# Re-timing the issue order of a fused decoder kernel: row loads and norms, softmax-sum steps in self-attention, and the end of each cross-attention group

A Trainium2 kernel in raw Bass, reviewed for correctness before it was run.

## The reference

~~~python
import numpy as np
import jax
import jax.numpy as jnp
def _softmax(x, axis=-1):
    return jax.nn.softmax(x, axis=axis)
def _gelu(x):
    return jax.nn.gelu(x, approximate=True)
def _silu(x):
    return jax.nn.silu(x)
def _sigmoid(x):
    return jax.nn.sigmoid(x)
def _layernorm(x, axis=-1, eps=1e-05):
    m = jnp.mean(x, axis=axis, keepdims=True)
    v = jnp.var(x, axis=axis, keepdims=True)
    return (x - m) / jnp.sqrt(v + eps)
def _scatter_add(tgt, idx, src, axis=0):
    return tgt.at[idx].add(src)
def _segment_sum(src, seg, n):
    return jax.ops.segment_sum(src, seg, n)
kernel_name = 'mk_decoder_preln_d1_seqx_r4_9330de'
def setup_inputs(seed: int=0):
    np.random.seed(seed)
    _w = jnp.asarray
    def _rec_inputs():
        import jax
        import jax.numpy as jnp
        _rk = jax.random.key(seed)
        x = -0.0003929 + 0.9999 * jax.random.normal(jax.random.fold_in(_rk, 1), (8, 256, 1024), jnp.float32)
        _lenS = 256 - jax.random.randint(jax.random.fold_in(_rk, 7), (8,), 0, max(1, 256 // 4) + 1, jnp.int32)
        _lenS2 = 256 - jax.random.randint(jax.random.fold_in(_rk, 8), (8,), 0, max(1, 256 // 4) + 1, jnp.int32)
        _ctx_4096P = jax.random.normal(jax.random.fold_in(_rk, 11), (8, 16, 1024), jnp.float32)
        _ctx_4096c = jax.random.dirichlet(jax.random.fold_in(_rk, 511), 0.3 * jnp.ones((16,), jnp.float32), (8, 256))
        _ctx_4096t = jnp.einsum('bsk,bkd->bsd', _ctx_4096c, _ctx_4096P)
        _ctx_4096t = _ctx_4096t * jax.lax.rsqrt(jnp.mean(jnp.square(_ctx_4096t)) + 1e-12) * 0.953939
        ctx_4096 = 2.81802e-05 + 1.00001 * (_ctx_4096t + 0.3 * jax.random.normal(jax.random.fold_in(_rk, 611), (8, 256, 1024), jnp.float32))
        return (x, ctx_4096)
    x, ctx_4096 = _rec_inputs()
    def _L0_attn_setup():
        import jax, jax.numpy as jnp
        import numpy as np
        HIDDEN = 1024
        N_HEADS = 32
        N_KV_HEADS = 8
        HEAD_DIM = HIDDEN // N_HEADS
        N_REP = N_HEADS // N_KV_HEADS
        KV_DIM = N_KV_HEADS * HEAD_DIM
        def _kaiming_uniform(key, out_f, in_f):
            bound = 1.0 / np.sqrt(in_f)
            return jax.random.uniform(key, (out_f, in_f), jnp.float32, -bound, bound)
        def bitnet_linear(x, weight, scale_param):
            s = jnp.maximum(jnp.mean(jnp.abs(weight), axis=1), 1e-08)
            binary_w = jnp.sign(weight / s[:, None])
            y = jnp.einsum('bsi,oi->bso', x, binary_w)
            y = y * (s * scale_param)[None, None, :]
            return jnp.nan_to_num(y, nan=0.0, posinf=1000000.0, neginf=-1000000.0)
        key = jax.random.key(seed)
        ks = jax.random.split(key, 5)
        return {'hidden_states': jax.random.normal(ks[0], (1, 512, HIDDEN), jnp.float32), 'q_weight': _kaiming_uniform(ks[1], HIDDEN, HIDDEN), 'q_scale': jnp.ones((HIDDEN,), jnp.float32), 'k_weight': _kaiming_uniform(ks[2], KV_DIM, HIDDEN), 'k_scale': jnp.ones((KV_DIM,), jnp.float32), 'v_weight': _kaiming_uniform(ks[3], KV_DIM, HIDDEN), 'v_scale': jnp.ones((KV_DIM,), jnp.float32), 'o_weight': _kaiming_uniform(ks[4], HIDDEN, HIDDEN), 'o_scale': jnp.ones((HIDDEN,), jnp.float32)}
    _L0_attn_all = _L0_attn_setup()
    _L0_attn_in = {k: v for k, v in _L0_attn_all.items() if k in ('q_weight', 'q_scale', 'k_weight', 'k_scale', 'v_weight', 'v_scale', 'o_weight', 'o_scale')}
    del _L0_attn_all
    def _L0_xattn_setup():
        import jax, jax.numpy as jnp
        import numpy as np
        B, N, NKV = (2, 512, 512)
        E = 1024
        H = 16
        HD = E // H
        LQ = E // 8
        LKV = E // 16
        key = jax.random.key(seed)
        ks = jax.random.split(key, 6)
        Q = jax.random.normal(ks[0], (B, N, E), dtype=jnp.float32)
        K = jax.random.normal(ks[1], (B, NKV, E), dtype=jnp.float32)
        Wq_d = jax.random.normal(ks[2], (E, LQ), dtype=jnp.float32) / np.sqrt(E)
        W_qk = jax.random.normal(ks[3], (LQ, H * LKV), dtype=jnp.float32) / np.sqrt(LQ)
        Wkv_d = jax.random.normal(ks[4], (E, LKV), dtype=jnp.float32) / np.sqrt(E)
        Wv_u = jax.random.normal(ks[5], (LKV, H * HD), dtype=jnp.float32) / np.sqrt(LKV)
        return {'Q': Q, 'K': K, 'Wq_d': Wq_d, 'W_qk': W_qk, 'Wkv_d': Wkv_d, 'Wv_u': Wv_u}
    _L0_xattn_all = _L0_xattn_setup()
    _L0_xattn_in = {k: v for k, v in _L0_xattn_all.items() if k in ('Wq_d', 'W_qk', 'Wkv_d', 'Wv_u')}
    del _L0_xattn_all
    def _L0_ffn_setup():
        import jax, jax.numpy as jnp
        import numpy as np
        HIDDEN = 1024
        INTER = 2752
        RANK = 256
        B, S = (2, 512)
        key = jax.random.key(seed)
        ks = jax.random.split(key, 7)
        sc = 0.02
        return {'x': jax.random.normal(ks[0], (B, S, HIDDEN), dtype=jnp.float32), 'U1': jax.random.normal(ks[1], (HIDDEN, RANK), dtype=jnp.float32) * sc, 'V1': jax.random.normal(ks[2], (RANK, 2 * INTER), dtype=jnp.float32) * sc, 'U2': jax.random.normal(ks[3], (INTER, RANK), dtype=jnp.float32) * sc, 'V2': jax.random.normal(ks[4], (RANK, HIDDEN), dtype=jnp.float32) * sc, 'b1': jax.random.normal(ks[5], (2 * INTER,), dtype=jnp.float32) * sc, 'b2': jax.random.normal(ks[6], (HIDDEN,), dtype=jnp.float32) * sc}
    _L0_ffn_all = _L0_ffn_setup()
    _L0_ffn_in = {k: v for k, v in _L0_ffn_all.items() if k in ('U1', 'V1', 'U2', 'V2', 'b1', 'b2')}
    del _L0_ffn_all
    return {'x': x, 'ctx_4096': ctx_4096, 'L0_attn_q_weight': _L0_attn_in['q_weight'], 'L0_attn_q_scale': _L0_attn_in['q_scale'], 'L0_attn_k_weight': _L0_attn_in['k_weight'], 'L0_attn_k_scale': _L0_attn_in['k_scale'], 'L0_attn_v_weight': _L0_attn_in['v_weight'], 'L0_attn_v_scale': _L0_attn_in['v_scale'], 'L0_attn_o_weight': _L0_attn_in['o_weight'], 'L0_attn_o_scale': _L0_attn_in['o_scale'], 'L0_xattn_Wq_d': _L0_xattn_in['Wq_d'], 'L0_xattn_W_qk': _L0_xattn_in['W_qk'], 'L0_xattn_Wkv_d': _L0_xattn_in['Wkv_d'], 'L0_xattn_Wv_u': _L0_xattn_in['Wv_u'], 'L0_ffn_U1': _L0_ffn_in['U1'], 'L0_ffn_V1': _L0_ffn_in['V1'], 'L0_ffn_U2': _L0_ffn_in['U2'], 'L0_ffn_V2': _L0_ffn_in['V2'], 'L0_ffn_b1': _L0_ffn_in['b1'], 'L0_ffn_b2': _L0_ffn_in['b2']}
def reference(x, ctx_4096, L0_attn_q_weight, L0_attn_q_scale, L0_attn_k_weight, L0_attn_k_scale, L0_attn_v_weight, L0_attn_v_scale, L0_attn_o_weight, L0_attn_o_scale, L0_xattn_Wq_d, L0_xattn_W_qk, L0_xattn_Wkv_d, L0_xattn_Wv_u, L0_ffn_U1, L0_ffn_V1, L0_ffn_U2, L0_ffn_V2, L0_ffn_b1, L0_ffn_b2):
    import jax
    import jax.numpy as jnp
    def _L0_attn_ref(hidden_states, q_weight, q_scale, k_weight, k_scale, v_weight, v_scale, o_weight, o_scale):
        import jax, jax.numpy as jnp
        import numpy as np
        HIDDEN = 1024
        N_HEADS = 32
        N_KV_HEADS = 8
        HEAD_DIM = HIDDEN // N_HEADS
        N_REP = N_HEADS // N_KV_HEADS
        KV_DIM = N_KV_HEADS * HEAD_DIM
        def _kaiming_uniform(key, out_f, in_f):
            bound = 1.0 / np.sqrt(in_f)
            return jax.random.uniform(key, (out_f, in_f), jnp.float32, -bound, bound)
        def bitnet_linear(x, weight, scale_param):
            s = jnp.maximum(jnp.mean(jnp.abs(weight), axis=1), 1e-08)
            binary_w = jnp.sign(weight / s[:, None])
            y = jnp.einsum('bsi,oi->bso', x, binary_w)
            y = y * (s * scale_param)[None, None, :]
            return jnp.nan_to_num(y, nan=0.0, posinf=1000000.0, neginf=-1000000.0)
        b, s, _ = hidden_states.shape
        q = bitnet_linear(hidden_states, q_weight, q_scale)
        k = bitnet_linear(hidden_states, k_weight, k_scale)
        v = bitnet_linear(hidden_states, v_weight, v_scale)
        q = q.reshape(b, s, N_HEADS, HEAD_DIM).transpose(0, 2, 1, 3)
        k = k.reshape(b, s, N_KV_HEADS, HEAD_DIM).transpose(0, 2, 1, 3)
        v = v.reshape(b, s, N_KV_HEADS, HEAD_DIM).transpose(0, 2, 1, 3)
        k = jnp.repeat(k, N_REP, axis=1)
        v = jnp.repeat(v, N_REP, axis=1)
        scores = jnp.einsum('bhqd,bhkd->bhqk', q, k) / np.sqrt(HEAD_DIM)
        attn = jax.nn.softmax(scores, axis=-1)
        out = jnp.einsum('bhqk,bhkd->bhqd', attn, v)
        out = out.transpose(0, 2, 1, 3).reshape(b, s, HIDDEN)
        return bitnet_linear(out, o_weight, o_scale)
    def _L0_xattn_ref(Q, K, Wq_d, W_qk, Wkv_d, Wv_u):
        import jax, jax.numpy as jnp
        import numpy as np
        B, N, NKV = (2, 512, 512)
        E = 1024
        H = 16
        HD = E // H
        LQ = E // 8
        LKV = E // 16
        b, n, _ = Q.shape
        nkv = K.shape[1]
        C_q = Q @ Wq_d
        C_kv = K @ Wkv_d
        CqWqk = (C_q @ W_qk).reshape(b, n, H, LKV)
        scores = jnp.einsum('bnhl,bkl->bhnk', CqWqk, C_kv) / jnp.sqrt(jnp.asarray(LKV, dtype=Q.dtype))
        attn = jax.nn.softmax(scores, axis=-1)
        V_up = (C_kv @ Wv_u).reshape(b, nkv, H, HD)
        out = jnp.einsum('bhnk,bkhd->bnhd', attn, V_up)
        return out.reshape(b, n, H * HD)
    def _L0_ffn_ref(x, U1, V1, U2, V2, b1, b2):
        import jax, jax.numpy as jnp
        import numpy as np
        HIDDEN = 1024
        INTER = 2752
        RANK = 256
        B, S = (2, 512)
        P = jnp.einsum('bsh,hr->bsr', x, U1)
        H = jnp.einsum('bsr,rf->bsf', P, V1) + b1
        gate, up = (H[..., :INTER], H[..., INTER:])
        act = jax.nn.silu(gate) * up
        Z = jnp.einsum('bsi,ir->bsr', act, U2)
        out = jnp.einsum('bsr,rh->bsh', Z, V2) + b2
        return out
    x = x + _L0_attn_ref(_layernorm(x, axis=-1), L0_attn_q_weight, L0_attn_q_scale, L0_attn_k_weight, L0_attn_k_scale, L0_attn_v_weight, L0_attn_v_scale, L0_attn_o_weight, L0_attn_o_scale)
    x = x + _L0_xattn_ref(_layernorm(x, axis=-1), ctx_4096, L0_xattn_Wq_d, L0_xattn_W_qk, L0_xattn_Wkv_d, L0_xattn_Wv_u)
    x = x + _L0_ffn_ref(_layernorm(x, axis=-1), L0_ffn_U1, L0_ffn_V1, L0_ffn_U2, L0_ffn_V2, L0_ffn_b1, L0_ffn_b2)
    return x
_drawn_inputs = setup_inputs
def setup_inputs(seed=0):
    import zlib
    import numpy as np
    out = dict(_drawn_inputs(seed))
    spreads = {'L0_attn_q_scale': (1.0, 0.2),
     'L0_attn_k_scale': (1.0, 0.2),
     'L0_attn_v_scale': (1.0, 0.2),
     'L0_attn_o_scale': (1.0, 0.2)}
    factors = {}
    for name, (base, spread) in spreads.items():
        noise = np.random.default_rng([zlib.crc32(name.encode()), seed]).standard_normal(out[name].shape)
        drawn = base * np.exp(spread * noise) if base else spread * noise
        out[name] = jnp.asarray(drawn.astype(out[name].dtype))
    for name, factor in factors.items():
        out[name] = (out[name] * factor).astype(out[name].dtype)
    return out
~~~

## The kernel before

This version passed the check below.

Parts that the change does not touch are left out, as marked.

~~~python
from contextlib import ExitStack
import concourse.bass as bass
from concourse import mybir
F32 = mybir.dt.float32
F32R = mybir.dt.float32r
F16 = mybir.dt.float16
ALU = mybir.AluOpType
ACT = mybir.ActivationFunctionType
AX = mybir.AxisListType
BATCH, SEQ, D = 8, 256, 1024
P = 128
TOK = BATCH * SEQ
KB = D // P
GT = 512
NG = TOK // GT
TILES = GT // P
GB = GT // SEQ
QT = SEQ // P
HEADS, KV_HEADS = 32, 8
HD = D // HEADS
REP = HEADS // KV_HEADS
KVD = KV_HEADS * HD
KT = KVD // P
UH = GB * REP
HP = REP // 2
SUB = 3 * HD
XH, XD = 16, 64
XPAIRS = XH // 2
LQ = 128
XUH = GB * 2
INTER, RANK = 2752, 256
RB = RANK // P
FB = (INTER + P - 1) // P
FLAST = INTER - (FB - 1) * P
CB = 4
CHUNKS = (FB + CB - 1) // CB
LN_EPS = 1e-5
SIGN_EPS = 1e-8
PASSES = ((0, 0), (0, 1), (1, 0))
TILE_AT = [*range(FB - 2), FB - 1, FB - 2]
AHEAD = 3
DOWN_BLOCKS = 4
VUP_LEAD = 3
LEAD = 2 * UH
TURN_SLOTS = (34, 35, 36, 37, 42, 43, 44, 45)
LAST_TURN_SLOTS = (34, 35, 36, 37, 40, 42, 43, 44)
Q_STACKS = 4
GROUP_HEADS = KV_HEADS * UH
SELF_UNITS = NG * KV_HEADS
SELF_HEADS = SELF_UNITS * UH
ON_SCALAR = (1, 3, 5, 7)
PT_RING, FOLD_RING = 8, 4
QB, VB, OB = KB, KB + KT, KB + 2 * KT
NSC = OB + KB
def attention_order(first, heads, side, lead, fill):
    order = []
    for n in range(AHEAD):
        if n + 1 == AHEAD:
            order += lead[0]
        order.append(("score", first + n))
    order.append(("exp", first))
    for piece in lead[1:]:
        order += piece
    rest, finish = [], []
    for n in range(heads + 1):
        if n + AHEAD < heads:
            order.append(("score", first + n + AHEAD))
        if n < heads:
            if n + 1 == heads:
                order += rest + fill
                rest = []
            order.append(("flip", first + n))
            if n + 1 < heads:
                order.append(("exp", first + n + 1))
            if finish and finish[0][0][0] == "xcopy":
                order += rest + finish.pop(0)
                rest = []
            order.append(("evac", first + n))
        order += rest
        rest = []
        for piece in side.get(n, []):
            order.append(piece[0])
            rest += piece[1:]
        if finish and n % XUH != 1 and n + 2 != heads:
            piece = finish.pop(0)
            order += piece[:1]
            rest += piece[1:]
        if n >= 1:
            m = n - 1
            if m % XUH == XUH - 1:
                unit = (first + m) // XUH
                values = [("values", GB * unit + b) for b in range(GB)] + [("xend", unit)]
                finish += [[("xcopy", unit)], [("xfin", unit), ("xfin_out", unit)]]
                if n < heads:
                    order += values
    return order + rest, values, finish
def self_order():
    turn = lambda ph, g, m, h: [("turn", ph, g, m, h), ("split", ph, g, m, h)]
    whole_turn = lambda m: turn("x", 0, m, 0) + turn("x", 0, m, 1)
    flip_sign = lambda i: [("sturn", i), ("sevac", i)]
    signs = lambda i: [("abs", i), ("sign", i)]
    row = lambda m: ("load", "x", 0, m)
    norm = lambda m: ("norm", "x", 0, m)
    q_parts = lambda g, tq: [[("q", g, tq, c)] + ([("q_out", g, tq)] if c == KB - 1 else []) for c in range(KB)]
    key = lambda g, kt: [("k", g, kt), ("k_out", g, kt)]
    value = lambda g, i: [("v", g, i), ("v_out", g, i)]
    o_parts = lambda g, i: [[("o", g, i, 0)], [("o", g, i, 1), ("o_out", g, i)]]
    top = lambda U: [("top", U), ("top_out", U)]
    score = lambda g, i: ("pre", g * GROUP_HEADS + i)
    inside = lambda parts, extra: [p for c, part in enumerate(parts) for p in part + extra.get(c, [])]
    order = [("ones",), row(0), row(1), ("scales_load",), ("wload", QB), row(2), row(3), norm(0), norm(1)]
    order += [("scales",), ("scales_out",)] + signs(QB) + [("wload", 0), norm(2)] + whole_turn(0) + [norm(3)] + flip_sign(QB)
    order += whole_turn(1) + whole_turn(2) + [("wload", VB)] + signs(0) + whole_turn(3)
    order += [("wload", VB + 1), ("wload", 1)] + flip_sign(0) + signs(VB) + key(0, 0) + [("wload", 2)]
# ... lines 115 to 117 left out
    order += [("wload", 4), ("v_out", 0, 1)]
    order += inside([part + [score(0, c)] for c, part in enumerate(q_parts(0, 1))],
                    {1: flip_sign(2), 3: signs(QB + 1), 6: flip_sign(QB + 1)}) + [("wload", 5)]
    order += inside(q_parts(0, 2), {1: signs(3), 3: top(0), 6: flip_sign(3)}) + signs(4) + [("wload", OB)]
    order += key(0, 1)
    order += inside([part + [score(0, UH + c)] for c, part in enumerate(q_parts(0, 3))], {4: flip_sign(4)})
    order.append(("two_banks",))
    for g in range(NG):
        side = {}
        def put(i, *piece, side=side):
            side.setdefault(i, []).extend(piece)
        if g:
            for i in range(2 * TILES - 4, 2 * TILES):
                for part in o_parts(g - 1, i):
                    put(2 * (i - 4), *part)
        for tq in range(4, KB):
            for c, part in enumerate(q_parts(g, tq)):
                put((tq - 4) * UH + 2 + c, *part)
        if g == 0:
            for tq, at in ((5, 1), (6, 9), (7, 17)):
                put(at, *signs(tq))
                put(at + 4, *flip_sign(tq))
                if tq < 7:
                    put(at + 1, ("wload", tq + 1))
            for i, at in enumerate((3, 13, 21, 41, 44, 48, 52, 56)):
                put(at, ("abs", OB + i))
                put(at + 1, ("sign", OB + i))
                put(at + 3, *flip_sign(OB + i))
            for i, at in ((1, 6), (2, 14), (3, 36), (4, 38), (5, 42), (6, 46), (7, 49)):
                put(at, ("wload", OB + i))
            for i, at in ((0, 51), (1, 60)):
                put(at, ("diag_o", i))
                put(at + 1, ("row_o", i))
                put(at + 2, ("row_o_out", i))
        if g + 1 < NG:
            for m, at in enumerate((8, 16, 24, 31) if g else (15, 20, 24, 31)):
                put(at, ("load", "x", g + 1, m))
                put(at + (5 if m < 3 else 9), ("norm", "x", g + 1, m))
            for m in range(TILES):
                for h in range(2):
                    put(TURN_SLOTS[2 * m + h], *turn("x", g + 1, m, h))
            chunks = [part for tq in range(3) for part in q_parts(g + 1, tq)]
            for c, part in enumerate(chunks):
                put(47 + c * 17 // len(chunks), *part)
        put(55, ("o_load", g, 0))
        if g + 1 < NG:
            put(57, ("o_load", g, 1))
        else:
            put(7, ("raw_load", 1))
            for m, at in enumerate((12, 16, 20, 36)):
                put(at, ("load", "c", 0, m))
            put(45, ("raw_split", 1))
            for m in range(TILES):
                for h in range(2):
                    put(LAST_TURN_SLOTS[2 * m + h], *turn("c", 0, m, h))
            for m, (at, norm_at) in enumerate(((38, 48), (43, 50), (45, 51), (47, 52))):
                put(at, ("load", "y", 0, m))
                put(norm_at, ("norm", "y", 0, m))
                put(norm_at + 4, ("bias", "y", 0, m))
                put(norm_at + 5, ("apply", "y", 0, m))
            for c in range(KB):
                put(47 + c, ("lowkv", 0, c))
            put(47 + KB - 1, ("lowkv_out", 0))
            for m in range(TILES):
                for h in range(2):
                    put(56 + 2 * m + h, *turn("y", 0, m, h))
            for i, at in ((0, 58), (2, 60), (3, 62)):
                put(at, ("raw_load", i))
        late = []
        ends = {}
        for i in range(GROUP_HEADS + 12):
            step = []
            if i < GROUP_HEADS:
                step.append(("tile", g * GROUP_HEADS + i))
            if i + LEAD < GROUP_HEADS:
                step.append(score(g, i + LEAD))
            if i % UH == 1 and i // UH + 1 < KV_HEADS:
                step += top(g * KV_HEADS + i // UH + 1)
            if g + 1 == NG and i in ends and i >= 7 * UH:
                step.append(ends.pop(i))
            step += side.get(i, [])
            s = (g * GROUP_HEADS + i - 5) // 4
            if i >= 5 and (i - 5) % 4 == 0 and i - 5 < GROUP_HEADS + 4:
                if i >= 9:
                    step.append(("sums", s - 1))
                    if (s - 1) % GB:
                        for k, piece in ((1, "sum_turn"), (4, "recip_turn"), (5, "finish")):
                            ends[i + k] = (piece, (s - 1) // GB)
                if i - 5 < GROUP_HEADS:
                    step += [("mix", s)] + ([("mix_out", s // GB)] if s % GB else [])
            if i in ends:
                step.append(ends[i])
            if i < GROUP_HEADS:
                order += step
            elif step:
                late.append(step)
        if g + 1 < NG:
            n = g + 1
            order += key(n, 0) + late[0] + late[1] + key(n, 1) + late[2] + late[3]
            order += value(n, 0) + late[4] + value(n, 1) + late[5]
            stream = [part for i in range(4) for part in o_parts(g, i)]
            for c in range(UH):
                order += [score(n, 2 * c), score(n, 2 * c + 1)] + stream[c]
                if c == 3:
                    order += top(n * KV_HEADS) + [("o_load", g, 2)]
            order.append(("o_load", g, 3))
            for part in q_parts(n, 3):
                order += part
        else:
            order += [("raw_split", 0)] + late[0] + late[1] + [("o_load", g, 1), ("load", "y", 1, 0)] + o_parts(g, 0)[0]
            order += late[2] + late[3] + late[4] + [("lowq", 0), ("lowq_out", 0), ("raw_split", 2), ("load", "y", 1, 1)] + late[5]
            order += o_parts(g, 0)[1]
            for i in range(1, 2 * TILES):
                for part in o_parts(g, i):
                    order += part
                if i in (1, 3):
                    order.append(("o_load", g, i // 2 + 2))
                if i == 2:
                    order += [("raw_split", 3), ("load", "y", 1, 2)]
                if i == 5:
                    order.append(("norm", "y", 1, 0))
                if i in (3, 4):
                    order += [("xq", 0, i - 3), ("xq_out", 0, i - 3)]
    return order
def z_turn(g, i):
    return [("turn", "z", g, i // 2, i % 2), ("split", "z", g, i // 2, i % 2)]
def down_piece(g, r, kb):
    n = DOWN_BLOCKS if g else DOWN_BLOCKS // 2
    return [("down", g, r, kb)] + ([("down_out", g, r)] if kb + n == KB else [])
def cross_order():
    tile = lambda g, t: ("y", g, t) if t < TILES else ("c", g, t - TILES)
    load = lambda g, t: ("load", *tile(g, t))
    turn = lambda g, t, h: [("turn", *tile(g, t), h), ("split", *tile(g, t), h)]
    whole = lambda *piece: [piece, (piece[0] + "_out", *piece[1:])]
    order = [("xg_load", 0, j) for j in range(XPAIRS)]
    vups = [whole("vup", 0, i) for i in range(VUP_LEAD + 1)]
    for g in range(NG):
        if g:
            low = [[("lowkv", g, c)] for c in range(KB)]
            order += sum(low[0:3], []) + whole("xq", g, 0) + sum(low[3:6], []) + whole("xq", g, 1)
            order += sum(low[6:8], []) + [("lowkv_out", g)] + values
            vups = [whole("vup", g, i) for i in range(VUP_LEAD + 1)]
            vups[0] += finish[0]
            vups[VUP_LEAD - 1] += finish[1]
        order += sum(vups, [])
        side = {}
        for j in range(XPAIRS):
            if g + 1 < NG:
                side[j * XUH] = [whole("xq", g, j + 2)] if j + 2 < XPAIRS else []
                if j + 1 < TILES:
                    side[j * XUH].append([("norm", "y", g + 1, j + 1)])
                side[j * XUH + 1] = [turn(g + 1, j, 0)]
                side[j * XUH + 3] = [turn(g + 1, j, 1)] if j + 1 < XPAIRS else []
                if j + 3 < 2 * TILES:
                    side[j * XUH + 3].append([load(g + 1, j + 3)])
            elif j + 2 < XPAIRS:
                side[j * XUH] = [whole("xq", g, j + 2)]
        lead = [whole("vup", g, i) for i in range(VUP_LEAD + 1, 2 * TILES)]
        side.setdefault(0, []).insert(0, lead[-1][1:])
        lead[-1] = lead[-1][:1]
        if g + 2 < NG:
            for j in range(3):
                side[(5 + j) * XUH + 3].append([load(g + 2, j)])
        if g + 2 == NG:
            for j in range(3):
                side[(5 + j) * XUH + 3].append([("load", "z", 0, j)])
        if g + 1 == NG:
            side.setdefault(0, []).append([("load", "z", 0, TILES - 1)])
            for j in range(TILES):
                if j + 1 < TILES:
                    side[j * XUH].append([("norm", "z", 0, j + 1)])
                side.setdefault(j * XUH + 1, []).append(z_turn(0, 2 * j))
                side.setdefault(j * XUH + 3, []).append(z_turn(0, 2 * j + 1))
            side.setdefault(3, []).append([("b1_load",)])
            side.setdefault(19, []).append([("b2_load",)])
            side.setdefault(22, []).append([("b1",), ("b1_out",)])
            for i, at in enumerate((11, 15)):
                side.setdefault(at, []).append([("u1_load", i)])
                side.setdefault(at + 7, []).append([("u1_split", i)])
                side.setdefault(at + 9, []).append([("u1_rest", i)])
            for c in range(2):
                side.setdefault(23 + 4 * c, []).append([("iw_load", c)])
        if g + 1 < NG:
            first_norm = ("norm", "y", g + 2, 0) if g + 2 < NG else ("norm", "z", 0, 0)
            fill = turn(g + 1, XPAIRS - 1, 1) + [("lowq", g + 1), first_norm, ("lowq_out", g + 1)]
        else:
            fill = down_piece(0, 0, 0) + down_piece(0, 0, 2)
        body, values, finish = attention_order(g * XPAIRS * XUH, XPAIRS * XUH, side, lead, fill)
        order += body
    order += values + finish[0] + [("iw", 0, 0), ("iw", 0, 1)] + down_piece(0, 0, 4) + finish[1]
    return order + down_piece(0, 0, 6) + [("phase", 3)]
def ffn_order():
    order = sum([down_piece(0, 1, kb) for kb in range(0, KB, DOWN_BLOCKS // 2)], [])
    for g in range(NG):
        plan = {f: [] for f in range(FB)}
        if g:
            for i in range(2 * TILES if g + 1 < NG else TILES):
                plan[i + 2].append([("y", g - 1, i), ("y_bias", g - 1, i), ("y_out", g - 1, i)])
                if i in (1, 3):
                    plan[i + 3].append([("y_load", g - 1, i // 2 + 2)])
        if g + 1 < NG:
            for i, f in enumerate((5, 6, 7, 11)):
                plan[f].append([("load", "z", g + 1, i)])
                plan[f + 1].append([("norm", "z", g + 1, i)])
            for i in range(2 * TILES):
                plan[i + 9].append(z_turn(g + 1, i))
            for i in range(2 * RB):
                plan[i + 17].append(down_piece(g + 1, i // 2, i % 2 * DOWN_BLOCKS))
        if g == 0:
            for c in range(2, CHUNKS):
                plan[CB * (c - 2)].insert(0, [("iw_load", c)])
            for i in range(RB):
                plan[3 + CB * i].append([("v2_load", i)])
        if g + 1 < NG:
            plan[FB - 2].append([("y_load", g, 0)])
            plan[FB - 1].append([("y_load", g, 1)])
# ... lines 334 to 341 left out
        for f in range(FB):
            order.append(("dw", g, f))
            if f + 2 < FB:
                order.append(("iw", g, f + 2))
            elif g + 1 < NG:
                order.append(("iw", g + 1, f + 2 - FB))
            order.append(("gu", g, f))
            order += [piece[0] for piece in plan[f]]
            if f:
                order.append(("z", g, f - 1))
            elif g:
                order += [("z", g - 1, FB - 1), ("z_out", g - 1)]
            for piece in plan[f]:
                order += piece[1:]
    last = NG - 1
    order += [("y", last - 1, 4), ("y", last - 1, 5), ("z", last, FB - 1), ("y_out", last - 1, 4), ("y_out", last - 1, 5)]
# ... lines 358 to 364 left out
ORDER = self_order() + [("phase", 2)] + cross_order() + ffn_order()
BANKED = {"scales": "scales_out", "sturn": "sevac", "turn": "split", "row_v": "row_v_out", "row_o": "row_o_out",
          "k": "k_out", "v": "v_out", "q": "q_out", "top": "top_out", "o": "o_out", "lowq": "lowq_out",
          "lowkv": "lowkv_out", "xq": "xq_out", "vup": "vup_out", "xfin": "xfin_out", "b1": "b1_out",
          "down": "down_out", "y": "y_out"}
CHUNKED = ("q", "o", "down", "lowkv")
def bank_uses():
    free, count, out, kept = [(b, None) for b in range(4)], [0] * 4, {}, {}
    back = {v: k for k, v in BANKED.items()}
    for step in ORDER:
        if step[0] in ("vup", "vup_out") and step[2] < VUP_LEAD:
            continue
        if step[0] in BANKED and not (step[0] in CHUNKED and step[-1]):
# ... lines 378 to 387 left out
def ordinals(*kinds):
    return {step: i for i, step in enumerate(s for s in ORDER if s[0] in kinds)}
def row_buffers():
    out, before, last, count = {}, {}, {}, {"xin": 0, "xres": 0}
# ... lines 392 to 410 left out
BANK_USE, LENT = bank_uses()
ROWS, ROWS_BEFORE = row_buffers()
SPLIT = ordinals("split")
NORM = ordinals("norm")
BN_OF = {}
# ... lines 416 to 418 left out
APPLIED_APART = [("y", 0, m) for m in range(TILES)]
POOL_NORM = {s: i for i, s in enumerate(s for s in NORM if s[1:] not in APPLIED_APART)}
SIGN = ordinals("sign")
EVAC_SIGN = ordinals("sevac")
STACK = ordinals("k_out", "q_out")
XSTACK = ordinals("xq_out")
Y_BIAS = ordinals("y_bias")
AFTER_STACK = ({("load", "x", g, m) for g in range(1, NG) for m in range(TILES)}
               | {("load", "c", 0, m) for m in range(TILES)}
               | {("wload", OB + i) for i in range(1, KB)} | {("wload", i) for i in (2, 3, 4, 5, QB + 1)})
STORES = {}
for _step in ORDER:
    if _step[0] in ("o_load", "y_load"):
        _ring, _b, _ = ROWS[_step]
        if _ring == "xres":
            STORES[_step] = sum(ROWS[s][1] == _b for s in STORES if ROWS[s][0] == "xres") + 1
class Port:
    def __init__(self, eng):
# ... lines 437 to 443 left out
def build_program(nc, x, ctx_in, wq, qs, wk, ks, wv, vs, wo, os_, wq_d, w_qk, wkv_d, wv_u,
                  u1, v1, u2, v2, b1, b2, out):
    ctx = ExitStack()
    def sb(name, shape, dt, where=ctx):
        return where.enter_context(nc.sbuf_tensor(name, shape, dt))
    def semaphore(name):
        return ctx.enter_context(nc.semaphore(name))
    x1 = nc.dram_tensor("x1_scratch", [TOK, D], F32, kind="Internal").ap()
    x2 = nc.dram_tensor("x2_scratch", [TOK, D], F32, kind="Internal").ap()
# ... lines 453 to 481 left out
    OT = [sb("attnT_hi", [P, KB, GT], F16, mem), sb("attnT_lo", [P, KB, GT], F16, mem)]
# ... lines 483 to 494 left out
    PT = wide[0:PT_RING]
# ... lines 496 to 534 left out
    bank = [ctx.enter_context(nc.psum_tensor(f"bank{i}", [P, GT], F32)) for i in range(8)]
# ... lines 536 to 548 left out
    sem = {n: semaphore(n) for n in names}
    proj_full = [semaphore(f"proj{i}_full") for i in range(4)]
    evacuated = [semaphore(f"turned{i}_evacuated") for i in range(2)]
    landed = {"xin": [semaphore(f"xin{i}_landed") for i in range(3)],
              "xres": [semaphore(f"x_res{i}_landed") for i in range(2)]}
    stored = [semaphore(f"x_res{i}_stored") for i in range(2)]
    top_stacked = [semaphore(f"top_rows{i}_stacked") for i in range(2)]
    stacked = [semaphore(f"hi_lo{i}_stacked") for i in range(2)]
    xstacked = [semaphore(f"xhi_lo{i}_stacked") for i in range(2)]
    xg_landed = [semaphore(f"x_group{j}_landed") for j in range(XPAIRS)]
    x2_stored = [semaphore(f"x2_stored{j}") for j in range(XPAIRS)]
    iw_landed = [semaphore(f"inner_weights{c}_landed") for c in range(CHUNKS)]
    last_stored = [semaphore(f"last_out_stored{m}") for m in range(TILES)]
    def bank_of(*out_step):
        if out_step[0] == "vup_out" and out_step[2] < VUP_LEAD:
            _, g, i = out_step
            return scores[(g * XPAIRS * XUH + i) % 3], sem["vup_full"], g * VUP_LEAD + i
        b, use, _ = BANK_USE[out_step]
        return proj[b], proj_full[b], use
    def copied_out(kind, *at):
# ... lines 569 to 584 left out
        if kind == "lowq_out":
            return sem["cq_lo"], at[0] + 1
        if kind == "lowkv_out":
            return sem["ckv_lo"], at[0] + 1
        if kind == "xq_out":
# ... lines 590 to 599 left out
    def bank_free(e, *out_step):
        if out_step[0] == "vup_out" and out_step[2] < VUP_LEAD:
            score_free(e, out_step[1] * XPAIRS * XUH + out_step[2])
            return
        giver = BANK_USE[out_step][2]
# ... lines 605 to 649 left out
    def rows_low(e):
        for kind in ("lowq_out", "lowkv_out"):
            _, full, use = bank_of(kind, NG - 1)
            e.wait_ge(full, use + 1)
    def all_valued(e):
        e.wait_ge(sem["valued"], NG * XPAIRS * GB)
    def turned_free(e, ph, g):
        if ph == "z" and g == 0:
# ... lines 658 to 662 left out
        if g:
            last_use = {"x": ("q_out", g - 1, KV_HEADS - 1), "y": ("lowq_out", g - 1), "c": ("lowkv_out", g - 1),
                        "z": ("down_out", g - 1, RB - 1)}[ph]
            _, full, use = bank_of(*last_use)
# ... lines 667 to 687 left out
    RAW_SPLIT = {1: 2, 0: 3, 2: 4, 3: 5}
    ROW_FIRST = {"v": (VB, KT), "o": (OB, KB)}
    row_numbers = {("v", 0): 0, ("o", 0): 1, ("o", 1): 2}
    def tensor_program(e):
        pe = e.eng
        for kind, *at in ORDER:
# ... lines 694 to 700 left out
            elif kind == "sturn":
# ... lines 702 to 709 left out
                t.then_inc(full, 1)
            elif kind == "turn":
                ph, g, m, half = at
                src, land, count = row_of("load", ph, g, m)
# ... lines 714 to 716 left out
                else:
                    e.wait_ge(*normed(("norm", ph, g, m)))
                bank_free(e, "split", *at)
                for i in range(4):
# ... lines 721 to 769 left out
            elif kind == "pre":
                n = at[0]
                g, tq, b, r = head_of(n)
                U = n // UH
# ... lines 774 to 783 left out
            elif kind == "top":
                U = at[0]
# ... lines 786 to 833 left out
            elif kind == "score":
                n = at[0]
                U = n // XUH
                g, j = divmod(U, XPAIRS)
                b, r = divmod(n % XUH, 2)
                S = scores[n % 3]
# ... lines 840 to 842 left out
                score_free(e, n)
                if n % (XPAIRS * XUH) < VUP_LEAD:
                    e.wait_ge(*copied_out("vup_out", g, n % (XPAIRS * XUH)))
                for a in range(QT):
                    for p in range(2):
# ... lines 848 to 851 left out
            elif kind == "flip":
# ... lines 853 to 861 left out
                t.then_inc(sem["flipped"], 1)
            elif kind == "values":
                s = at[0]
                U, b = divmod(s, GB)
                g, j = divmod(U, XPAIRS)
                e.wait_ge(sem["xv_dve"], 4 * (g + 1))
                e.wait_ge(sem["xv_act"], 4 * (g + 1))
# ... lines 869 to 904 left out
            elif kind == "lowkv":
                g, kb = at
                J, full, use = bank_of("lowkv_out", g)
                if kb % 4 == 0:
                    group_turned(e, "c", g, kb // 4)
                if kb == 0:
                    e.wait_ge(sem["raw_lo"], RAW_SPLIT[1])
                    bank_free(e, "lowkv_out", g)
                for wp, ap in PASSES:
                    t = pe.matmul(J[:, :], wkv[wp][:, kb, :, :].rearrange("p c n -> p (c n)"), actT["c"][ap][:, kb, :],
# ... lines 915 to 917 left out
            elif kind == "xq":
# ... lines 919 to 922 left out
                bank_free(e, "xq_out", g, j)
                for n, (wp, ap) in enumerate(PASSES):
                    t = pe.matmul(J[:, :], wqk[wp][:, j * P:(j + 1) * P], cq[:, ap, :], start=n == 0, stop=n == 2)
                t.then_inc(full, 1)
# ... lines 927 to 937 left out
            elif kind == "xfin":
                U = at[0]
# ... lines 940 to 964 left out
            elif kind == "gu":
                g, f = at
                W = g * FB + f
# ... lines 968 to 970 left out
                for part in ranks:
                    e.wait_ge(sem["p_lo"], RB * g + part[-1] + 1)
                    for s in range(halves):
                        G = bank[(2 * W + s) % 4]
# ... lines 975 to 982 left out
            elif kind == "z":
                g, f = at
                W = g * FB + f
# ... lines 986 to 1007 left out
    def scalar_program(e):
        act = e.eng
        for kind, *at in ORDER:
# ... lines 1011 to 1044 left out
            elif kind == "top_out":
                U = at[0]
# ... lines 1047 to 1058 left out
            elif kind == "mix_out":
                U = at[0]
# ... lines 1061 to 1064 left out
            elif kind == "exp":
                n = at[0]
                U = n // XUH
# ... lines 1068 to 1071 left out
                if n > 2:
                    e.wait_ge(sem["flipped"], n - 2)
                for a, total in enumerate(x_sums_of(n)):
                    t = act.activation(Pb[:, a * SEQ:(a + 1) * SEQ], S[:, a * SEQ:(a + 1) * SEQ], ACT.Exp,
                                       bias=mx[:, a:a + 1], accum_out=total)
# ... lines 1077 to 1084 left out
            elif kind == "apply":
                buf, land, count = row_of("load", *at)
                st = bn[BN_OF["norm", *at][0]]
                e.wait_ge(sem["y_bias_set"], at[2] + 1)
                act.activation(buf[:, :], buf[:, :], ACT.Identity, bias=st[:, 14:15], scale=st[:, 15:16]).then_inc(
# ... lines 1090 to 1092 left out
            elif kind == "raw_split":
# ... lines 1094 to 1101 left out
                else:
# ... lines 1103 to 1106 left out
                    act.activation(hi, buf[:, :], ACT.Copy).then_inc(sem["raw_hi"], 1)
            elif kind in ("lowq_out", "lowkv_out"):
                g = at[0]
                J, full, use = bank_of(kind, g)
                e.wait_ge(full, use + 1)
                if kind == "lowq_out":
                    if g == 0:
                        e.wait_ge(sem["summed"], GB * SELF_UNITS)
                    if g:
                        _, full, use = bank_of("xq_out", g - 1, XPAIRS - 1)
                        e.wait_ge(full, use + 1)
                    act.activation(cq[:, 0, :], J[:, :], ACT.Copy).then_inc(sem["cq_hi"], 1)
                else:
                    if g == 0:
                        e.wait_ge(sem["sign_set"], NSC)
                    if g > 1:
                        e.wait_ge(sem["scored"], (g - 1) * XPAIRS * XUH)
                    act.activation(ckv[g % 2][:, 0, :], J[:, :], ACT.Copy).then_inc(sem["ckv_hi"], 1)
            elif kind == "xq_out":
# ... lines 1126 to 1134 left out
            elif kind == "vup_out" and at[1] % 2:
# ... lines 1136 to 1138 left out
                if g:
                    e.wait_ge(sem["valued"], g * XPAIRS * GB)
                t = act.activation(xv[:, i // 2, GT:2 * GT], J[:, :], ACT.Copy)
                t.then_inc(sem["xv_act"], 1)
            elif kind == "xcopy":
                U = at[0]
# ... lines 1145 to 1163 left out
            elif kind == "iw":
                g, f = at
                W = g * FB + f
# ... lines 1167 to 1174 left out
            elif kind == "dw":
                g, f = at
                W = g * FB + f
# ... lines 1178 to 1183 left out
            elif kind == "gu":
                g, f = at
                W = g * FB + f
# ... lines 1187 to 1212 left out
    def phase_done(e, phase):
# ... lines 1214 to 1219 left out
        else:
            e.wait_ge(sem["xadded"], NG * XPAIRS)
            e.wait_ge(sem["xnormed"], NG * XPAIRS)
            for j in range(XPAIRS):
                e.wait_ge(x2_stored[j], 16 * NG)
    def vector_program(e):
        dve = e.eng
        for kind, *at in ORDER:
# ... lines 1228 to 1247 left out
            elif kind == "sevac":
# ... lines 1249 to 1251 left out
                t.then_inc(sem["sign_set"], 1)
            elif kind == "norm":
                k = NORM[(kind, *at)]
                buf, land, count = row_of("load", *at)
                st = bn[BN_OF["norm", *at][0]]
                e.wait_ge(land, count)
                if BN_OF["norm", *at][1]:
                    e.wait_ge(*normed(BN_OF["norm", *at][1]))
                for i in range(2):
                    t = dve.bn_stats(st[:, 6 * i:6 * i + 6], buf[:, GT * i:GT * (i + 1)])
# ... lines 1262 to 1274 left out
            elif kind == "bias":
                k = NORM[("norm", *at)]
                st = bn[BN_OF["norm", *at][0]]
                e.wait_ge(sem["ln_pow"], k + 1)
                dve.tensor_tensor(st[:, 14:15], st[:, 12:13], st[:, 15:16], ALU.mult).then_inc(sem["y_bias_set"], 1)
# ... lines 1280 to 1341 left out
            elif kind == "pre":
                n = at[0]
                g, tq, b, r = head_of(n)
                U = n // UH
# ... lines 1346 to 1351 left out
            elif kind == "top_out":
                U = at[0]
# ... lines 1354 to 1358 left out
            elif kind == "sum_turn":
                U = at[0]
# ... lines 1361 to 1367 left out
            elif kind == "recip_turn":
                U = at[0]
# ... lines 1370 to 1405 left out
            elif kind == "raw_split":
# ... lines 1407 to 1417 left out
                else:
                    hi, lo = (a[:, :, :].rearrange("p k n -> p (k n)") if i == 0 else a[:, :]
                              for a in (wqd if i == 0 else wqk))
                    dve.tensor_tensor(lo, buf[:, :], hi.bitcast(F32), ALU.subtract).then_inc(sem["raw_lo"], 1)
            elif kind in ("lowq_out", "lowkv_out"):
                g = at[0]
                J, full, use = bank_of(kind, g)
# ... lines 1425 to 1436 left out
            elif kind == "vup_out" and at[1] % 2 == 0:
# ... lines 1438 to 1440 left out
                if g:
                    e.wait_ge(sem["valued"], g * XPAIRS * GB)
                t = dve.tensor_copy(xv[:, i // 2, 0:GT], J[:, :])
                t.then_inc(sem["xv_dve"], 1)
            elif kind == "xend":
                U = at[0]
# ... lines 1447 to 1450 left out
            elif kind == "xfin_out":
                U = at[0]
# ... lines 1453 to 1486 left out
            elif kind == "dw":
                g, f = at
                W = g * FB + f
# ... lines 1490 to 1493 left out
            elif kind == "gu":
                g, f = at
                W = g * FB + f
# ... lines 1497 to 1539 left out
    def gpsimd_program(e):
# ... lines 1541 to 1549 left out
        for kind, *at in ORDER:
            if kind == "tile" and at[0] % 2:
# ... lines 1552 to 1555 left out
                pool.tensor_tensor(fold[f % FOLD_RING][:, :], PT[2 * f % PT_RING][:, :], PT[(2 * f + 1) % PT_RING][:, :],
                                   ALU.add).then_inc(sem["folded"], 1)
            elif kind == "norm":
                k = NORM[(kind, *at)]
                buf, land, count = row_of("load", *at)
                st = bn[BN_OF["norm", *at][0]]
                e.wait_ge(sem["ln_stat"], 3 * k + 3)
                e.wait_ge(sem["consts"], 5)
# ... lines 1564 to 1568 left out
            elif kind == "finish":
                U = at[0]
# ... lines 1571 to 1586 left out
            elif kind == "xfin_out":
                U = at[0]
                g, j = divmod(U, XPAIRS)
                xs = xg[:, :, j * P:(j + 1) * P]
                e.wait_ge(sem["xnormed"], U + 1)
# ... lines 1592 to 1604 left out
            elif kind == "iw":
                g, f = at
                W = g * FB + f
# ... lines 1608 to 1612 left out
    def sync_program(e):
        sp = e.eng
        reload, stack = [], None
        for kind, *at in ORDER:
# ... lines 1617 to 1620 left out
            elif kind in ("wload", "load", "o_load", "u1_load", "v2_load", "y_load"):
# ... lines 1622 to 1629 left out
                elif kind == "load":
# ... lines 1631 to 1633 left out
                    elif ph == "z":
                        for j in range(XPAIRS):
                            e.wait_ge(x2_stored[j], 16 * (g + 1))
                    src = {"x": x, "y": x1, "c": ctx_in, "z": x2}[ph]
# ... lines 1638 to 1646 left out
                else:
                    for j in range(XPAIRS):
                        e.wait_ge(x2_stored[j], 16 * (at[0] + 1))
                    sp.dma_start(buf[:, :], rows(x2, at[0] * TILES + at[1])).then_inc(land, 16)
# ... lines 1651 to 1661 left out
            elif kind == "q_out":
                g, tq = at
                U = g * KV_HEADS + tq
# ... lines 1665 to 1673 left out
            elif kind == "top_out":
                U = at[0]
# ... lines 1676 to 1723 left out
            elif kind == "xfin_out":
                U = at[0]
                g, j = divmod(U, XPAIRS)
                e.wait_ge(sem["xadded"], U + 1)
                sp.dma_start(cols(x2, g, j), xg[:, :, j * P:(j + 1) * P]).then_inc(x2_stored[j], 16)
# ... lines 1729 to 1733 left out
            elif kind == "iw_load":
                c = at[0]
                if c == 0:
                    rows_low(e)
                    _, full, use = bank_of("xq_out", NG - 1, XPAIRS - 1)
                    e.wait_ge(full, use + 1)
                    for b in range(2):
# ... lines 1741 to 1765 left out
            elif kind == "b2_load":
                rows_low(e)
                e.wait_ge(sem["scored"], (NG - 1) * XPAIRS * XUH)
                sp.dma_start(b2_all[:, :], b2.rearrange("(o n) -> o n", o=1).to_broadcast([P, D])).then_inc(
                    sem["b2_landed"], 16)
# ... lines 1771 to 1806 left out
_INS = ["x", "ctx_4096", "L0_attn_q_weight", "L0_attn_q_scale", "L0_attn_k_weight", "L0_attn_k_scale",
# ... lines 1808 to 1810 left out
def kernel(**inputs):
# ... lines 1812 to 1816 left out
    for name in _INS:
# ... lines 1818 to 1821 left out
        args.append(nc.dram_tensor(f"in_{name}", a.shape, mybir.dt.from_np(a.dtype), kind="ExternalInput").ap())
    args.append(nc.dram_tensor("out", (TOK, D), F32, kind="ExternalOutput").ap())
# ... lines 1824 to 1827 left out
~~~

## The change

The change keeps every instruction and moves only where steps stand in the shared `ORDER` list that all engine programs walk. Self-attention loads and normalises the next group's rows earlier, and takes the softmax-sum turn two slots later so that Vector need not wait right behind the sums matmul. Cross-attention holds back the second-to-last unit's `xfin` and `xfin_out` until after `lowkv_out`, and shifts some norms and half-turns to slots with more room. The aim is fewer stalls, with the arithmetic unchanged.

~~~diff
--- before.py
+++ after.py
@@ -80,9 +80,9 @@
         rest = []
         for piece in side.get(n, []):
             order.append(piece[0])
             rest += piece[1:]
-        if finish and n % XUH != 1 and n + 2 != heads:
+        if finish and n % XUH != 1 and n + 2 < heads:
             piece = finish.pop(0)
             order += piece[:1]
             rest += piece[1:]
         if n >= 1:
@@ -149,11 +149,12 @@
                 put(at, ("diag_o", i))
                 put(at + 1, ("row_o", i))
                 put(at + 2, ("row_o_out", i))
         if g + 1 < NG:
-            for m, at in enumerate((8, 16, 24, 31) if g else (15, 20, 24, 31)):
+            for m, (at, norm_at) in enumerate(((2, 9), (6, 13), (14, 21), (22, 29)) if g else
+                                              ((15, 20), (20, 25), (24, 29), (27, 33))):
                 put(at, ("load", "x", g + 1, m))
-                put(at + (5 if m < 3 else 9), ("norm", "x", g + 1, m))
+                put(norm_at, ("norm", "x", g + 1, m))
             for m in range(TILES):
                 for h in range(2):
                     put(TURN_SLOTS[2 * m + h], *turn("x", g + 1, m, h))
             chunks = [part for tq in range(3) for part in q_parts(g + 1, tq)]
@@ -200,9 +201,9 @@
             if i >= 5 and (i - 5) % 4 == 0 and i - 5 < GROUP_HEADS + 4:
                 if i >= 9:
                     step.append(("sums", s - 1))
                     if (s - 1) % GB:
-                        for k, piece in ((1, "sum_turn"), (4, "recip_turn"), (5, "finish")):
+                        for k, piece in ((3, "sum_turn"), (4, "recip_turn"), (5, "finish")):
                             ends[i + k] = (piece, (s - 1) // GB)
                 if i - 5 < GROUP_HEADS:
                     step += [("mix", s)] + ([("mix_out", s // GB)] if s % GB else [])
             if i in ends:
@@ -254,20 +255,20 @@
     for g in range(NG):
         if g:
             low = [[("lowkv", g, c)] for c in range(KB)]
             order += sum(low[0:3], []) + whole("xq", g, 0) + sum(low[3:6], []) + whole("xq", g, 1)
-            order += sum(low[6:8], []) + [("lowkv_out", g)] + values
+            order += sum(low[6:8], []) + [("lowkv_out", g)] + finish[0] + values
             vups = [whole("vup", g, i) for i in range(VUP_LEAD + 1)]
-            vups[0] += finish[0]
-            vups[VUP_LEAD - 1] += finish[1]
+            vups[0] += finish[1]
+            vups[VUP_LEAD - 1] += finish[2]
         order += sum(vups, [])
         side = {}
         for j in range(XPAIRS):
             if g + 1 < NG:
                 side[j * XUH] = [whole("xq", g, j + 2)] if j + 2 < XPAIRS else []
                 if j + 1 < TILES:
-                    side[j * XUH].append([("norm", "y", g + 1, j + 1)])
-                side[j * XUH + 1] = [turn(g + 1, j, 0)]
+                    side.setdefault(j * XUH if j else 2, []).append([("norm", "y", g + 1, j + 1)])
+                side.setdefault(j * XUH + (1 if j + 2 < XPAIRS else 0), []).append(turn(g + 1, j, 0))
                 side[j * XUH + 3] = [turn(g + 1, j, 1)] if j + 1 < XPAIRS else []
                 if j + 3 < 2 * TILES:
                     side[j * XUH + 3].append([load(g + 1, j + 3)])
             elif j + 2 < XPAIRS:
@@ -284,9 +285,9 @@
         if g + 1 == NG:
             side.setdefault(0, []).append([("load", "z", 0, TILES - 1)])
             for j in range(TILES):
                 if j + 1 < TILES:
-                    side[j * XUH].append([("norm", "z", 0, j + 1)])
+                    side.setdefault(j * XUH if j else 2, []).append([("norm", "z", 0, j + 1)])
                 side.setdefault(j * XUH + 1, []).append(z_turn(0, 2 * j))
                 side.setdefault(j * XUH + 3, []).append(z_turn(0, 2 * j + 1))
             side.setdefault(3, []).append([("b1_load",)])
             side.setdefault(19, []).append([("b2_load",)])
@@ -303,9 +304,9 @@
         else:
             fill = down_piece(0, 0, 0) + down_piece(0, 0, 2)
         body, values, finish = attention_order(g * XPAIRS * XUH, XPAIRS * XUH, side, lead, fill)
         order += body
-    order += values + finish[0] + [("iw", 0, 0), ("iw", 0, 1)] + down_piece(0, 0, 4) + finish[1]
+    order += finish[0] + values + finish[1] + [("iw", 0, 0), ("iw", 0, 1)] + down_piece(0, 0, 4) + finish[2]
     return order + down_piece(0, 0, 6) + [("phase", 3)]
 def ffn_order():
     order = sum([down_piece(0, 1, kb) for kb in range(0, KB, DOWN_BLOCKS // 2)], [])
     for g in range(NG):
~~~

## The check

The check is the build for the chip, then a run in the instruction-level simulator with its race detector on. The run must end, and the outputs must be finite and agree with the reference within bounds. The ways it can end:

A. it passes
B. a data race: two accesses to the same memory (SBUF, PSUM or DRAM) that nothing orders, a PSUM bank conflict among them
C. a semaphore race: a wait that different increments can meet, or an increment or clear that is not ordered with a wait and can change what the wait sees
D. deadlock or hang: instructions wait on each other for ever, whether the build finds the cycle, the simulator stops, or the run times out
E. NaN or inf turns up in an output or on the way
F. wrong values: finite, but they differ from the reference by more than the check allows
G. a read of memory that was never written or still holds another tile's data, or an access out of bounds
H. the build refuses the kernel: no space, an operand or instruction that the hardware rules do not allow, or a check of the builder such as low-precision accumulation
I. the chip stops the program with an error

## The review, before the run

Every engine walks `ORDER`, and waits compare against counts. A reordering is therefore safe only if each step still appears exactly once and the count of each wait can still be reached. The moved pieces are counted below.

**Cross-attention tail, safe.** `XUH` is 4 and `heads` is 32.
- With `n + 2 < heads`, the `xfin` of unit 6 is no longer popped at n = 31. `finish` therefore returns three entries: `[xfin 6, xfin_out 6]`, `[xcopy 7]`, `[xfin 7, xfin_out 7]`.
- Both callers place all three. The loop uses `finish[0] + values`, then `vups[0] += finish[1]` and `vups[VUP_LEAD - 1] += finish[2]`. The final line uses all three as well.
- `xfin_out 6` still precedes `xend 7`, and `xfin 6` still precedes `xcopy 7`, as in mid-stream.
- By then `lowkv`, `xq 0` and `xq 1` have given back their banks, and `bank_uses` recomputes its assignment from the new order.

**Cross-attention side slots, safe.**
- Only `side[4j]` and `side[4j+3]` are assigned with `=`. The new keys 2, 24 and 28 come through `setdefault` or after the assignment, so nothing is overwritten.
- The norm of tile 1 at n = 2 still precedes its turn at n = 5.
- The half-0 turns of tiles 6 and 7 move one slot earlier, still after their loads.

**Row loads in self-attention, some doubt.**
- The norm of row 3 moves to slot 33 in group 0 and slot 29 later, ahead of the first turn at slot 34.
- If row 3 shares an xin buffer with row 0, its load waits for the turns at 34 and 35 while Vector already waits for that load. The body of `row_buffers` is not shown, so this stays open. If it fails, it fails as a hang.

**Sum steps, the least trusted place.** `ends[i + k]` now uses k = 3, 4, 5 in place of 1, 4, 5. `UH` = 2·4 = 8 and `GROUP_HEADS` = 64. The loop runs i = 0..75, and each non-empty step with i ≥ 64 becomes one entry of `late`.
- Sums with odd `s - 1` fall at i = 13, 21, …, 61, 69.
- Before the change, i = 61 gave `sum_turn` at 62, `recip_turn` at 65 and `finish` at 66. i = 69 gave 70, 73 and 74. The non-empty late steps were 65, 66, 69, 70, 73 and 74. That is six entries, exactly `late[0]` to `late[5]`.
- After the change, i = 61 gives `sum_turn` at 64, which is no longer below `GROUP_HEADS`. i = 69 gives 72, 73 and 74. The non-empty steps are 64, 65, 66, 69, 72, 73 and 74, which makes seven entries.

No `side` key reaches 64, so nothing else changes this count. Both tails still name only `late[0]` through `late[5]`. The branch for `g + 1 < NG` ends its use with `value(n, 1) + late[5]`, and the last group's tail ends its use with `late[5]` too.

`late[5]` is now `recip_turn` of unit 8g+7. `late[6]`, which holds `("finish", 8g+7)`, is never added to `ORDER`. The last key/value head of every group loses its finish step.

**Consequence.** `finish` is a GpSimd step that completes a unit after its reciprocals, and the `o` projection must wait for all eight units of its group. Its wait code is hidden, but the earlier version passed a race detector, so that wait must depend on the eighth finish.

In group 0 only seven finishes are issued before `("o", 0, 0, 0)`. TensorE stops within that projection. Group 1's tiles come later in TensorE's own stream, so no later finish can supply the missing increment. Scalar, Vector, GpSimd and SP then wait behind TensorE. This is the unsatisfiable semaphore wait that the Trainium skill's "Debugging Trainium Hangs" page lists as a cause of kernel hangs.

Other outcomes are less likely. A hidden lookup keyed on the missing step would stop the build. A projection without a counted wait would read unwritten `attnT` rows. Numerics are untouched by the edit.

Chances: A 3%, B 2%, C 2%, D 86%, E 1%, F 2%, G 2%, H 2%, I 0%.

Forecast: D

## The result

The version deadlocked.

~~~text
DeadlockException: Deadlock detected!
simulate(): machine quiescent with 41 timeline(s) still parked — deadlock:
  core 0 I-10811: parked on SemWait { wait: SyncWait { sync_type: semaphore, id: 186, ant_name: Some("proj0_full"), wait_mode: sem_ge_imm, wait_value: Some(29), wait_reg: None }, receive_overhead_ns: 4 }
  core 0 I-13880: parked on SemWait { wait: SyncWait { sync_type: semaphore, id: 186, ant_name: Some("proj0_full"), wait_mode: sem_ge_imm, wait_value: Some(28), wait_reg: None }, receive_overhead_ns: 7 }
  core 0 I-13882: parked on DeviceAcquire { device: Engine { engine: DVE, component: WAIT_STAGE }, role: OTHER, parts: DeviceParts { mask: 65535, mode: 0 } }
  core 0 I-17093: parked on SemWait { wait: SyncWait { sync_type: semaphore, id: 128, ant_name: Some("tile_exped"), wait_mode: sem_ge_imm, wait_value: Some(66), wait_reg: None }, receive_overhead_ns: 8 }
  core 0 I-234: parked on SemWait { wait: SyncWait { sync_type: semaphore, id: 139, ant_name: Some("o_dve"), wait_mode: sem_ge_imm, wait_value: Some(4), wait_reg: None }, receive_overhead_ns: 0 }
  core 0 I-2407: parked on DeviceAcquire { device: Engine { engine: PE, component: WAIT_STAGE }, role: OTHER, parts: DeviceParts { mask: 65535, mode: 0 } }
  core 0 I-2407: parked on SemWait { wait: SyncWait { sync_type: semaphore, id: 138, ant_name: Some("attn_lo"), wait_mode: sem_ge_imm, wait_value: Some(8), wait_reg: None }, receive_overhead_ns: 29 }
  core 0 I-2408: parked on DeviceAcquire { device: Engine { engine: PE, component: WAIT_STAGE }, role: OTHER, parts: DeviceParts { mask: 65535, mode: 0 } }
  core 0 I-2409: parked on DeviceAcquire { device: Engine { engine: PE, component: WAIT_STAGE }, role: OTHER, parts: DeviceParts { mask: 65535, mode: 0 } }
  core 0 I-2410: parked on DeviceAcquire { device: Engine { engine: PE, component: WAIT_STAGE }, role: OTHER, parts: DeviceParts { mask: 65535, mode: 0 } }
  core 0 I-2411: parked on DeviceAcquire { device: Engine { engine: PE, component: WAIT_STAGE }, role: OTHER, parts: DeviceParts { mask: 65535, mode: 0 } }
  core 0 I-2412: parked on DeviceAcquire { device: Engine { engine: PE, component: WAIT_STAGE }, role: OTHER, parts: DeviceParts { mask: 65535, mode: 0 } }
  core 0 I-2413: parked on DeviceAcquire { device: Engine { engine: PE, component: WAIT_STAGE }, role: OTHER, parts: DeviceParts { mask: 65535, mode: 0 } }
  core 0 I-2414: parked on DeviceAcquire { device: Engine { engine: PE, component: WAIT_STAGE }, role: OTHER, parts: DeviceParts { mask: 65535, mode: 0 } }
  cor
~~~

## The repair

A later version passed the same check. Against the failing version:

~~~diff
--- before.py
+++ after.py
@@ -196,19 +196,19 @@
                 step += top(g * KV_HEADS + i // UH + 1)
             if g + 1 == NG and i in ends and i >= 7 * UH:
                 step.append(ends.pop(i))
             step += side.get(i, [])
             s = (g * GROUP_HEADS + i - 5) // 4
             if i >= 5 and (i - 5) % 4 == 0 and i - 5 < GROUP_HEADS + 4:
                 if i >= 9:
                     step.append(("sums", s - 1))
                     if (s - 1) % GB:
-                        for k, piece in ((3, "sum_turn"), (4, "recip_turn"), (5, "finish")):
+                        for k, piece in ((3 if i < 60 else 1, "sum_turn"), (4, "recip_turn"), (5, "finish")):
                             ends[i + k] = (piece, (s - 1) // GB)
                 if i - 5 < GROUP_HEADS:
                     step += [("mix", s)] + ([("mix_out", s // GB)] if s % GB else [])
             if i in ends:
                 step.append(ends[i])
             if i < GROUP_HEADS:
                 order += step
             elif step:
                 late.append(step)
~~~

## Why

**The fault.** The changed line is `for k, piece in ((3, "sum_turn"), (4, "recip_turn"), (5, "finish")):`. It is wrong in combination with the lines that consume `late`, which the change left alone.

`ends[i + k]` sets the slot of each piece. A step with `i` below `GROUP_HEADS` (64) goes straight into `order`. A later one is appended to `late` through `elif step:`, only if non-empty. Both group tails then name `late[0]` to `late[5]` and nothing more.

**The count.** Only the last two odd sums, at i = 61 (unit 8g+6) and i = 69 (unit 8g+7), reach slots from 64 up.
- Before: `sum_turn`, `recip_turn` and `finish` fell at 62, 65, 66 and at 70, 73, 74. With the sums at 65 and 69, the non-empty late slots were 65, 66, 69, 70, 73, 74: six.
- Failing version: they fall at 64, 65, 66 and at 72, 73, 74. The late slots are 64, 65, 66, 69, 72, 73, 74: seven.

The new entry at slot 64 shifts every index by one. `late[5]` is now slot 73, `recip_turn` of unit 8g+7. Slot 74, `("finish", 8g+7)`, is `late[6]` and never enters `ORDER`.

**How the message arises.** In code order, the eighth finish of group 0 should stand at the end of `value(n, 1) + late[5]`, ahead of group 1's first scores and of `("o", 0, 0, 0)` in `stream[0]`. With it missing, group 0 issues seven finishes, units 0 to 6.

The tool shows I-2407 parked on `attn_lo` with `wait_value: Some(8)`, and the instructions after it held at `component: WAIT_STAGE` of engine PE. The value 8 matches `KV_HEADS` units of one group. TensorE therefore waits for an increment that no remaining reachable step makes.

The next finish, unit 8, belongs to group 1 and stands in code order behind `("tile", 65)`. One timeline is parked on `tile_exped` at 66, which fits GpSimd waiting for tiles 64 and 65. Other timelines are parked on `proj0_full` at 28 and 29 and on `o_dve` at 4, which fits work downstream of TensorE. The root is a missing step; the rest are consequences.

**The repair.** `(3 if i < 60 else 1, "sum_turn")` puts back the old offset for i = 61 and i = 69. The late slots are again 65, 66, 69, 70, 73, 74. `late[5]` holds the eighth finish once more, so the increment exists. This cures the fault rather than hiding it: no wait was weakened, and a missing piece of work is restored.

Only the i = 61 half is needed for the count. With i = 69 left at offset 3 the slots would be 65, 66, 69, 72, 73, 74, also six (not run). The hard-coded list of six stays as fragile as before.

The repair touches nothing else. The earlier row loads and norms, the cross-attention tail and the moved side slots all remain in the version that passed, so none of them caused this deadlock.

**Not settled.** The wait and increment lines for `attn_lo`, `o_dve` and `tile_exped` are left out, so are many of those on `proj0_full`, and the tool text is cut off. Which engine holds each secondary wait is inferred from names and values.

## On a chip

The fault would also hang a chip, because the engine programs are generated from `ORDER` and the finish step is simply absent from it, so the wait for 8 on `attn_lo` cannot be met. This rests on the code, the simulator's report and the Trainium skill's "Debugging Trainium Hangs" page, which gives an unsatisfiable semaphore wait as a cause of kernel hangs; no chip run is shown.

## The review in hindsight

The review was right in letter and cause. The deciding step was to count the non-empty steps from slot 64 up before and after the change: "The non-empty steps are 64, 65, 66, 69, 72, 73 and 74, which makes seven entries." It then set that number against the consumers, which name only `late[0]` to `late[5]`. It also checked that no `side` key reaches 64, which closes the other way the count could change.

The prediction that TensorE would stop at the first `o` projection of group 0 fits I-2407 on `attn_lo` at 8, though the message does not name the step. The wait line was left out, and the review argued its existence from the earlier version passing the race detector. That inference held.

The review left the earlier row-3 norm open as a possible hang. The passing version keeps those lines, so that suspicion was not the fault. No real flaw remains.

## What to carry to other kernels

When a schedule builder collects spilled steps into a list and a tail places them by fixed index, a shift of one offset can change how many entries the list has. Recount the non-empty entries over the last trips and compare with the highest index consumed. In a change that only reorders steps, check first that every step still appears exactly once: a dropped producer can show up as a semaphore wait one short, far from the edited line.
